# A change to a kernel

A Trainium2 kernel in raw Bass. Each change is traced through the code before it is run; then its result is given, and at the end why.

## The inputs

From the reference program:

~~~python
kernel_name = 'mk_adaln_attn_ffn_d1_seqx_r4_3b4c06'
~~~

The reference program's inputs, by name, type and shape:

~~~text
x: float32 [32, 64, 1024]
itok_B_0_2: int32 [32]
itok_B_0_7: int32 [32]
L0_cond_W: float32 [1024, 1024]
L0_cond_lora_A: float32 [5, 1024, 32]
L0_cond_lora_B_w: float32 [1024, 32]
L0_attn_w_qkv: float32 [1536, 1024]
L0_attn_b_qkv: float32 [1536]
L0_attn_w_o: float32 [1024, 1024]
L0_attn_b_o: float32 [1024]
L0_cond2_W: float32 [1024, 1024]
L0_cond2_Wr: float32 [8, 1024]
L0_cond2_A: float32 [8, 16, 1024]
L0_cond2_B: float32 [8, 1024, 16]
L0_ffn_W_base: float32 [1024, 1024]
L0_ffn_b_base: float32 [1024]
L0_ffn_W_router: float32 [8, 1024]
L0_ffn_A: float32 [8, 16, 1024]
L0_ffn_B: float32 [8, 1024, 16]
~~~

## The kernel

This version passes the check below. Parts that the changes do not touch are left out, as marked.

~~~python
import numpy as np
import concourse.bass as bass
from concourse import mybir
from collections import namedtuple
from contextlib import ExitStack
F32 = mybir.dt.float32
F32R = mybir.dt.float32r
BF16 = mybir.dt.bfloat16
I32 = mybir.dt.int32
ALU = mybir.AluOpType
ACT = mybir.ActivationFunctionType
AX = mybir.AxisListType
P = 128
BATCH, SEQ, D = 32, 64, 1024
TOK = BATCH * SEQ
UNITS = TOK // P
BPU = P // SEQ
KT = D // P
HEADS, KVH, HD = 32, 8, 32
GRP = HEADS // KVH
# ... lines 21 to 23 left out
BANK = 512
NCH = QKV // BANK
# ... lines 26 to 28 left out
GATED = EXP + ERS
FOUT = D + GATED
FCOLS = FOUT + GATED
FCH = 256
# ... lines 33 to 36 left out
HALF = KT // 2
def need(engine, semaphore, value):
    if isinstance(value, int) and value <= 0:
        return
    engine.wait_ge(semaphore, value)
Programs = namedtuple("Programs", "sync scalar gpsimd vector tensor")
def build(nc, a):
    with ExitStack() as ctx:
        names = {}
        def sem(name):
            if name not in names:
                names[name] = ctx.enter_context(nc.semaphore(name))
            return names[name]
        a = dict(a, attn=nc.dram_tensor("attn_scratch", (UNITS, P, KT * P), F32, kind="Internal").ap())
        psum = ctx.enter_context(nc.psum_tensor("psum", [P, 8, BANK], F32))
        with ExitStack() as shared:
            _, lb1_h = (shared.enter_context(nc.sbuf_tensor(n, shape, dt)) for n, shape, dt in (
                ("slots_0_1", [P, 2, D], F32), ("lb_h", [P, KT, P], F32R)))
        ring = ctx.enter_context(nc.sbuf_tensor("ring", [P, 4, D], F32))
        with ExitStack() as shared:
            _, x1, x1_out, a_raw, index = (shared.enter_context(nc.sbuf_tensor(n, shape, dt)) for n, shape, dt in (
                ("x_place", [P, 2, D], F32), ("x1", [P, D], F32), ("x1_out", [P, D], F32),
                ("a_raw", [P, BPU, KT, LR], F32), ("index", [1, BATCH], I32)))
        with ExitStack() as shared:
            _, wo_raw = (shared.enter_context(nc.sbuf_tensor(n, shape, F32)) for n, shape in (
                ("c_h_place", [P, 4, D]), ("wo_raw", [P, 2, D])))
        c = ctx.enter_context(nc.sbuf_tensor("c_high_low", [P, 2, 2, KT, FCH], F32R))
        c_h, c_l = c[:, 0, :, :, :], c[:, 1, :, :, :]
        with ExitStack() as second:
            fold2 = fold_ffn(nc, a, sem, second, psum, ring, c, wo_raw)
            forward, begin_forward, first_weights = feed_forward(nc, a, sem, second, psum, ring, c_h, c_l, wo_raw, x1, x1_out, fold2)
# ... lines 68 to 74 stand in the diff
            def _(sp):
                for stage in (folding1, attend, folding2, forward):
                    stage.sync(sp)
            @block.scalar
            def _(act):
                for stage in (folding1, attend, folding2, forward):
                    stage.scalar(act)
            @block.gpsimd
            def _(pool):
                for stage in (folding1, attend, folding2, forward):
                    stage.gpsimd(pool)
            @block.vector
            def _(dve):
                for stage in (folding1, attend, folding2, forward):
                    stage.vector(dve)
            @block.tensor
            def _(pe):
                for stage in (folding1, attend, folding2, forward):
                    stage.tensor(pe)
def halves(c, b):
    flat = c[:, b, :, :].rearrange("p k c -> p (k c)")
    return flat[:, 0:D], flat[:, D:2 * D]
def by_tile(flat):
    return flat.rearrange("p (k t) -> p k t", k=KT)
class Fold:
# ... lines 100 to 102 left out
    FIRST = 4
    def __init__(self, sem, tag, psum, ring, c, odd, w_dram, c_dram, lb_dram, last_width,
                 w_raw, w_h, w_l, lb_h, lb_l, out_h, out_l, lora_h, lora_l, sums=None):
        self.psum, self.ring, self.c, self.c_h, self.c_l, self.odd = psum, ring, c, c[:, 0, :, :, :], c[:, 1, :, :, :], odd
        self.w_dram, self.c_dram, self.lb_dram, self.last_width = w_dram, c_dram, lb_dram, last_width
        self.w_raw, self.w_h, self.w_l, self.lb_h, self.lb_l = w_raw, w_h, w_l, lb_h, lb_l
        self.out_h, self.out_l, self.lora_h, self.lora_l = out_h, out_l, lora_h, lora_l
        self.chunks = c_dram.shape[0]
        self.sums = sums
        if sums is not None:
# ... lines 113 to 118 left out
        self.w_loaded = [sem(f"{tag}_w_loaded{k}") for k in range(KT)]
        self.w_high, self.w_low = sem(f"{tag}_w_high"), sem(f"{tag}_w_low")
        self.chunk_loaded = [sem(f"{tag}_chunk_loaded{h}") for h in range(2)]
        self.chunk_high, self.chunk_low = sem(f"{tag}_chunk_high"), sem(f"{tag}_chunk_low")
# ... lines 123 to 134 left out
    def buffer(self, e):
        return (e + self.odd) % 2
    def half(self, h):
        return slice(h * HALF, (h + 1) * HALF)
    def raw_chunk(self, h):
        return self.ring[:, h, :].rearrange("p (k c) -> p k c", k=HALF)
    def first_ps(self, i):
        return self.psum[:, i % self.FIRST, i // self.FIRST * FCH:(i // self.FIRST + 1) * FCH] if i < KT else self.psum[:, self.FIRST, 0:FCH]
# ... lines 143 to 146 left out
    def load_chunk(self, sp, ch, h):
        sp.dma_start(self.raw_chunk(h), self.c_dram[bass.ds(ch, 1), :, self.half(h), :].rearrange("o p k c -> (o p) k c")).then_inc(self.chunk_loaded[h], 16)
    def load_next_chunk(self, sp, ch):
        for h in range(2):
            sp.wait_ge(self.chunk_low, 2 * ch - 1 + h)
            self.load_chunk(sp, ch, h)
    def load_w(self, sp, k):
        sp.dma_start(self.w_raw[k], self.w_dram[:, k, :]).then_inc(self.w_loaded[k], 16)
    def load_lora(self, sp):
        sp.dma_start(self.lb_raw, self.lb_dram).then_inc(self.lb_loaded, 16)
    def high_half(self, act, ch, e, h):
        act.wait_ge(self.chunk_loaded[h], 16 * (ch + 1))
        act.activation(self.c_h[:, self.buffer(e), self.half(h), :], self.raw_chunk(h), ACT.Copy).then_inc(self.chunk_high, 1)
# ... lines 160 to 162 left out
    def high_w(self, act, k):
        act.wait_ge(self.w_loaded[k], 16)
        act.activation(self.w_h[:, k, :], self.w_raw[k], ACT.Copy).then_inc(self.w_high, 1)
    def high_lora(self, act):
        act.wait_ge(self.lb_loaded, 16)
        act.wait_ge(self.w_low, KT)
# ... lines 169 to 171 left out
    def high_out(self, act, i, j, e, width, src):
        dst = self.out_h(i, j, e, width) if i < KT else self.lora_h(j, e, width)
        act.activation(dst, src, ACT.Copy).then_inc(self.out_high, 1)
    def copy_side(self, act, ch, e, i, width):
# ... lines 176 to 178 left out
        act.activation(self.sums[:, i % self.GROUP, 0:width], self.tile_ps(e, i, 2 * width)[:, width:2 * width], ACT.Copy).then_inc(self.copied, 1)
    def high_first(self, act):
        for i in range(self.TILES):
            act.wait_ge(self.done, i + 1 + (self.FIRST if i < self.FIRST else 0))
            if self.FIRST <= i < KT:
                act.wait_ge(self.out_low, i - self.FIRST + 1)
# ... lines 185 to 205 left out
    def low_half(self, dve, ch, e, h):
        dve.wait_ge(self.chunk_high, 2 * ch + h + 1)
        high = self.c_h[:, self.buffer(e), self.half(h), :]
        dve.tensor_tensor(self.c_l[:, self.buffer(e), self.half(h), :], self.raw_chunk(h), high.bitcast(F32), ALU.subtract).then_inc(self.chunk_low, 1)
# ... lines 210 to 212 left out
    def low_lora(self, dve):
        dve.wait_ge(self.lb_high, 1)
        high = self.lb_h[:, :, 0:self.lr].bitcast(F32)
        if self.narrow:
            dve.tensor_copy(self.lb_l[:, :, 0:self.high_cols], self.lb_h[:, :, 0:self.high_cols].bitcast(F32))
            dve.memset(self.lb_l[:, :, self.high_cols:P].bitcast(F32), 0.0)
            low = self.lb_h[:, :, self.high_cols:P]
        else:
            low = self.lb_l[:, :, :]
        dve.tensor_tensor(low, self.lb_raw, high, ALU.subtract).then_inc(self.lb_low, 1)
    def low_out(self, dve, i, j, e, width, src):
        pairs = [(self.out_l(i, j, e, width), self.out_h(i, j, e, width), src)] if i < KT else self.lora_l(j, e, width, src)
        for lo, hi, part in pairs:
# ... lines 226 to 249 left out
    def low_w(self, dve, k):
        dve.wait_ge(self.w_high, k + 1)
        dve.tensor_tensor(self.w_l[:, k, :], self.w_raw[k], self.w_h[:, k, :].bitcast(F32), ALU.subtract).then_inc(self.w_low, 1)
    def products(self, pe, out, i, k, e, width, start, only=None, beside=False):
        cols = slice(i * P, (i + 1) * P)
        sh, sl = (self.w_h[:, k, cols], self.w_l[:, k, cols]) if i < KT else (self.lb_h[:, k, :], self.lb_l[:, k, :])
        ch, cl = (c[:, self.buffer(e), k, 0:width] for c in (self.c_h, self.c_l))
        if beside:
            both = self.c[:, :, self.buffer(e), k, 0:width]
            passes = ((sh, both, out), (sl, ch, out[:, 0:width]))
        elif i == KT and self.narrow:
            passes = ((sh, ch, out), (sl, cl, out))
        else:
            passes = ((sh, ch, out), (sh, cl, out), (sl, ch, out))
        for n in range(len(passes)) if only is None else (only,):
            stationary, moving, to = passes[n]
            mm = pe.matmul(to, stationary, moving, start=start and n == 0, stop=k == KT - 1 and n == len(passes) - 1, skip_group_check=True)
        if k == KT - 1 and n == len(passes) - 1:
            mm.then_inc(self.done, 1)
        return mm
    def first(self, pe, k):
        if k % HALF == 0:
            pe.wait_ge(self.chunk_low, k // HALF + 1)
        for n in range(3):
            if n == 0:
                pe.wait_ge(self.w_high, k + 1)
            elif n == 2:
                pe.wait_ge(self.w_low, k + 1)
            for i in range(KT):
                self.products(pe, self.first_ps(i), i, k, 0, FCH, k == 0 and i < self.FIRST, n)
    def first_lora(self, pe):
        pe.wait_ge(self.lb_low, 1)
        for k in range(KT):
            self.products(pe, self.first_ps(KT), KT, k, 0, FCH, k == 0)
    def later(self, pe):
        def step(j, e, width, last):
            ch = 2 * j + e
            for g in range(0, self.TILES, self.GROUP):
                for k in range(KT):
                    if g == 0 and k % HALF == 0:
                        pe.wait_ge(self.chunk_low, 2 * ch + k // HALF + 1)
                    for i in range(g, g + self.GROUP):
                        if k == 0 and not (isinstance(ch, int) and ch == 1 and g == 0):
                            pe.wait_ge(self.out_low, ch * self.TILES + i + 1 - 2 * self.GROUP)
                        beside = last and self.sums is not None
                        mm = self.products(pe, self.tile_ps(e, i, 2 * width if beside else width), i, k, e, width, k == 0, beside=beside)
                    if last and g + self.GROUP == self.TILES and k < KT - 1:
                        mm.then_inc(self.w_free, 1)
        self.later_chunks(pe, step)
def fold_qkv(nc, a, sem, keep, psum, ring, c, lb_h):
    def sb(name, shape, dt=F32R, stack=keep):
        return stack.enter_context(nc.sbuf_tensor(name, shape, dt))
    with nc.sbuf_tensor("w_raw", [P, KT, D], F32) as raw:
        w_raw = [raw[:, k, :] for k in range(KT)]
    chunks = QKV // FCH
    p1_h, p1_l = sb("p1_h", [P, chunks - 1, KT, FCH]), sb("p1_l", [P, chunks - 1, KT, FCH])
    end_h, end_l = sb("end_h", [P, KT, FCH + BPU * LR]), sb("end_l", [P, KT, FCH + BPU * LR])
    pb = sb("pb", [P, QKV])
    with ExitStack() as st:
        w_h, w_l = sb("w_h", [P, KT, D], stack=st), sb("w_l", [P, KT, D], stack=st)
        lb_l = sb("lb_l", [P, KT, P], stack=st)
    def part(p1, end):
        def columns(i, j, e, w):
            if isinstance(j, int) and 2 * j + e == chunks - 1:
                return end[:, i, 0:w]
            return p1[:, bass.ds(2 * j + e, 1), i, :].rearrange("p o c -> p (o c)")
        return columns
    def up(j, e, w):
        return pb[:, bass.ds((2 * j + e) * FCH, w)]
    def low_rows(j, e, w, src):
        r = slice(LR, 2 * LR)
        out = up(j, e, w)[r]
        return [(out, out, src[r])]
    fold = Fold(sem, "f1", psum, ring, c, 0, a["w_cond"], a["wqkv_t"], a["lora_b"], FCH,
# ... lines 324 to 343 stand in the diff
        fold.high_first(act)
        fold.high_later(act, begin_next)
# ... lines 346 to 361 stand in the diff
    return Programs(sync, scalar, gpsimd, vector, tensor)
def load_unit(sp, sem, a, ring, u, half):
    cols = slice(half * HALF * P, (half + 1) * HALF * P)
    sp.dma_start(ring[:, 3, cols], a["x_t"][bass.ds(u, 1), :, half * HALF:(half + 1) * HALF, :]
                 .rearrange("o p k t -> (o p) (k t)")).then_inc(sem(f"x_in{half}"), 16)
def attention(nc, a, sem, keep, psum, ring, c_h, c_l, a_raw, index, fold1, fold2):
    def sb(name, shape, dt=F32):
        return keep.enter_context(nc.sbuf_tensor(name, shape, dt))
    w_h, w_l, pb = fold1.weights_h, fold1.weights_l, fold1.pb
    x_raw = by_tile(ring[:, 3, :])
    x_h, x_l = (by_tile(part) for part in halves(c_h, 0))
    a_h, a_l = (w[1][:, :, FCH:FCH + BPU * LR] for w in (w_h, w_l))
    low4 = sb("low4", [P, 4, LR])
    lows = sb("lows", [P, P], F32R)
    qkv = sb("qkv", [P, QKV])
    b_bc = sb("b_bc", [P, QKV])
# ... lines 378 to 393 left out
    mask_r = sb("mask_r", [P, BANK], BF16)
    mask_f = prob[:, 0, :, :, :].rearrange("p g c k -> p (g c k)")
    out = [psum[:, n, :].rearrange("p (o c) -> p o c", o=2) for n in range(2)] + [psum[:, 2, 0:FCH], psum[:, 3, 0:FCH]]
    down_ps = psum[:, 3, FCH:FCH + BPU * LR]
# ... lines 398 to 412 left out
        sem(n) for n in ("s_done", "s_max", "s_sub", "s_exp", "s_sum", "s_inv", "s_norm"))
# ... lines 414 to 436 left out
    def sync(sp):
# ... lines 438 to 446 left out
        def step(u, main, score, value, nxt):
# ... lines 448 to 451 left out
            if score and not value:
                sp.wait_ge(fold2.chunk_low, 2)
                for k in range(fold2.early):
                    fold2.load_w(sp, k)
            if score and not main:
                sp.wait_ge(half_done, 2 * UNITS)
                for k in range(fold2.early, KT):
                    fold2.load_w(sp, k)
                sp.wait_ge(x_low, 2 * UNITS)
                fold2.load_lora(sp)
                sp.wait_ge(fold2.w_low, fold2.early)
# ... lines 463 to 468 left out
        sp.wait_ge(fold1.lb_low, 1)
        for half in range(2):
            load_unit(sp, sem, a, ring, 0, half)
        sp.wait_ge(fold1.done, fold1.TILES * (fold1.chunks - 1))
# ... lines 473 to 475 left out
        sp.wait_ge(fold1.done, fold1.TILES * fold1.chunks)
# ... lines 477 to 481 left out
        sp.wait_ge(stored, 16 * UNITS)
    def high_x(act, u, half):
        act.wait_ge(x_in[half], 16 * (u + 1))
        need(act, half_done, 2 * u + half - 1)
        act.activation(x_h[:, ks(half), :], x_raw[:, ks(half), :], ACT.Copy).then_inc(x_high, 1)
    def high_a(act, u):
        act.wait_ge(a_in, 32 * (u + 1))
        need(act, low_done, u)
        act.activation(a_h[:, :, :].rearrange("p k (b r) -> p b k r", b=BPU), a_raw[:, :, :, :], ACT.Copy).then_inc(a_high, 1)
# ... lines 491 to 494 left out
    def scalar(act):
        def queries(v, turn, at, n0, n1):
            return act.activation(q_h[:, :, n0:n1, :].rearrange("p b n t -> p n b t"), q_ps(turn, at, n1 - n0), ACT.Copy)
        def values_out(w, b):
# ... lines 499 to 501 left out
            act.activation(attn[:, :, b, :], s_ps[:, b, :].rearrange("p (k t) -> p k t", k=KT), ACT.Copy).then_inc(pv_out, 1)
        def probs_high(w, b):
            act.wait_ge(pt_done, 2 * w + b + 1)
            act.activation(pt_h[:, :, :, :, :].rearrange("p q j g t -> p q (j g t)"), t_ps[:, :, :], ACT.Copy).then_inc(pt_high, 1)
# ... lines 506 to 514 left out
        def step(u, main, score, value, nxt):
# ... lines 516 to 518 left out
            if score:
                act.wait_ge(qkv_out, v + 1)
                act.activation(v_hl[:, 0, :, :, :, :].rearrange("p q j h d -> p (q j h d)"), qkv[:, QK:QKV], ACT.Copy).then_inc(v_high, 1)
# ... lines 522 to 535 left out
            if score:
                act.wait_ge(qk_t, 3 * v + 1)
                need(act, k_low, v)
                act.activation(keys[:, :], t_ps[:, 0, 0:QUADS * P], ACT.Copy).then_inc(k_out, 1)
# ... lines 540 to 543 left out
                for c in range(4):
                    act.activation(k_h[:, :, :, c, :].rearrange("p q b t -> p (q b) t"), k_tiles(), ACT.Copy, scale=hmask[:, c:c + 1]).then_inc(k_high, 1)
# ... lines 546 to 566 left out
            if main:
# ... lines 568 to 573 left out
                act.activation(lows[:, :], low_ps, ACT.Copy).then_inc(low_high, 1)
# ... lines 575 to 577 left out
            elif main:
                act.wait_ge(half_done, 2 * UNITS)
# ... lines 580 to 582 left out
        act.activation(mask_l[:, :], mask_f[:, BANK:BANK + P], ACT.Copy).then_inc(mask_ready, 1)
        fold2.high_chunk(act, 0, 0)
        steps(act, step)
    def gpsimd(pool):
        def split_x(u, half):
            pool.wait_ge(x_high, 2 * u + half + 1)
            pool.tensor_tensor(x_l[:, ks(half), :], x_raw[:, ks(half), :], x_h[:, ks(half), :].bitcast(F32), ALU.subtract).then_inc(x_low, 1)
        def split_a(u):
            pool.wait_ge(a_high, u + 1)
            pool.tensor_tensor(a_l[:, :, :].rearrange("p k (b r) -> p b k r", b=BPU), a_raw[:, :, :, :],
                               a_h[:, :, :].bitcast(F32).rearrange("p k (b r) -> p b k r", b=BPU), ALU.subtract).then_inc(a_low, 1)
# ... lines 594 to 598 left out
        def step(u, main, score, value, nxt):
            v = u - 1
            if score:
                pool.wait_ge(rot_re, v + 1)
                pool.tensor_tensor(roped[:, :, :, 0], roped[:, :, :, 0], rot_t[:, 0, :, :], ALU.subtract).then_inc(rotated, 1)
# ... lines 604 to 617 left out
        pool.wait_ge(fold1.done, fold1.TILES * fold1.chunks)
# ... lines 619 to 621 left out
    def vector(dve):
        def rotate(v, part):
# ... lines 624 to 626 left out
            last.then_inc((rot_re, rot_im)[part], 1)
        def probs_low(w, b):
            dve.wait_ge(pt_high, 2 * w + b + 1)
            dve.tensor_tensor(pt_l[:, :, :, :, :].rearrange("p q j g t -> p q (j g t)"), t_ps[:, :, :],
                              pt_h[:, :, :, :, :].bitcast(F32).rearrange("p q j g t -> p q (j g t)"), ALU.subtract).then_inc(pt_low, 1)
        def queries(v, turn, at, n0, n1):
            dve.tensor_tensor(q_l[:, :, n0:n1, :].rearrange("p b n t -> p n b t"), q_ps(turn, at, n1 - n0),
                              q_h[:, :, n0:n1, :].bitcast(F32).rearrange("p b n t -> p n b t"), ALU.subtract).then_inc(qk_low, 1)
# ... lines 635 to 638 left out
        def inverse_sum(v, b, summed=False):
            dve.wait_ge(s_exp, 2 * v + b + 1)
            if not summed:
                dve.tensor_reduce(row(ssum, b), flat(b), AX.X, ALU.add).then_inc(s_sum, 1)
                dve.wait_ge(s_sum, UNITS + b if isinstance(v, int) and v == UNITS - 1 else v + 1)
            dve.reciprocal(row(sinv, b), row(ssum, b)).then_inc(s_inv, 1)
        def step(u, main, score, value, nxt):
# ... lines 646 to 650 left out
            if score:
# ... lines 652 to 658 left out
                dve.tensor_tensor(v_hl[:, 1, :, :, :, :].rearrange("p q j h d -> p (q j h d)"), qkv[:, QK:QKV],
                                  v_hl[:, 0, :, :, :, :].rearrange("p q j h d -> p (q j h d)").bitcast(F32), ALU.subtract).then_inc(v_low, 1)
# ... lines 661 to 673 left out
            if score:
# ... lines 675 to 694 left out
                scores = s_ps[:, :, :].rearrange("p g (c k) -> p (g c) k", k=SEQ)
                def less_max(b):
                    dve.wait_ge(s_done, 2 * v + b + 1)
                    dve.tensor_reduce(row(smax, b), scores, AX.X, ALU.max).then_inc(s_max, 1)
                    dve.wait_ge(s_max, 2 * v + b + 1)
                    dve.tensor_tensor(flat(b), scores, row(smax, b).unsqueeze(2).to_broadcast([P, 2 * KVH, SEQ]), ALU.subtract).then_inc(s_sub, 1)
# ... lines 701 to 711 left out
            if main:
                dve.wait_ge(low_high, u + 1)
                rows = slice(2 * LR, 3 * LR)
                dve.tensor_tensor(lows[rows, :], low_ps[rows, :], lows[rows, :].bitcast(F32), ALU.subtract).then_inc(low_ready, 1)
# ... lines 716 to 719 left out
                for n in range(NCH):
                    dve.wait_ge(qkv_done, NCH * u + n + 1)
                    to, bias = (t[:, n * BANK:(n + 1) * BANK].rearrange("p (o c) -> p o c", o=2) for t in (qkv, b_bc))
                    dve.tensor_tensor(to, out[n] if n < NCH - 1 else psum[:, 2:4, 0:FCH], bias, ALU.add).then_inc(bank_out if n < NCH - 1 else qkv_out, 1)
        fold2.low_chunk(dve, 0, 0)
        steps(dve, step)
    def tensor(pe):
# ... lines 727 to 738 left out
        def project(u, k, part):
            if k % HALF == 0 and part == 0:
                pe.wait_ge(x_low, 2 * u + k // HALF + 1)
            if k == 0 and part == 0:
                pe.wait_ge(a_low, u + 1)
            if isinstance(u, int) and u == 0 and part == 0:
                pe.wait_ge(fold1.out_low, (fold1.chunks - 1) * fold1.TILES + max(k + 1, 2 * fold1.GROUP))
            for n, p in parts(k)[part]:
                first = k == 0 and p == 0
# ... lines 748 to 753 left out
                mm = pe.matmul(to, sx[:, k, :], moving(w, n, k), start=first, stop=False, skip_group_check=True)
                if k == KT - 1 and n == 3 and p == len(PASSES) - 1:
                    mm.then_inc(low_done, 1)
            if k == KT - 1 and part == 0:
                transpose_down(u)
            if k % HALF == HALF - 1 and part == len(PASSES) - 1:
                mm.then_inc(half_done, 1)
        def transpose_qk(v, turns):
# ... lines 762 to 765 left out
            for turn in turns:
# ... lines 767 to 769 left out
                for at, n in enumerate(tiles):
                    col = (QUADS * GRP + int(n[1]) if isinstance(n, str) else n) * P
                    mm = pe.transpose(t_ps[:, to, at * P:(at + 1) * P], flat[:, col:col + P], ident[:, :])
                mm.then_inc(qk_t, 1)
        def scores(v, b):
# ... lines 775 to 780 left out
            for g in range(2):
                pe.matmul(s_ps[:, g, :], mask_l[:, :], mask_r[:, :], start=True, stop=False)
                for q in range(QUADS):
                    o = s_ps[:, g, q * 4 * SEQ:(q + 1) * 4 * SEQ]
                    cols = slice(q * GRP + 2 * g, q * GRP + 2 * g + 2)
                    for n, (qq, kk) in enumerate(((q_h, k_h), (q_h, k_l), (q_l, k_h))):
                        mm = pe.matmul(o, qq[:, b, cols, :].rearrange("p g t -> p (g t)"), kk[:, q, b, :, :].rearrange("p c t -> p (c t)"),
                                       start=False, stop=q == QUADS - 1 and n == 2)
            mm.then_inc(s_done, 1)
        def transpose_p(v, b):
# ... lines 791 to 793 left out
            for q in range(QUADS):
                for j in range(2):
                    for g in range(2):
                        at = (j * 2 + g) * P
                        c = q * 4 + j * 2
                        mm = pe.transpose(t_ps[:, q, at:at + P], prob[:, b, g, c:c + 2, :].rearrange("p c k -> p (c k)"), ident[:, :])
            mm.then_inc(pt_done, 1)
        def attend(v, b):
# ... lines 802 to 807 left out
            for vv, pp in ((vb_h, pt_h), (vb_l, pt_h), (vb_h, pt_l)):
                if pp is pt_l:
                    pe.wait_ge(pt_low, 2 * v + b + 1)
                for q in range(QUADS):
                    for j in range(2):
                        mm = pe.matmul(s_ps[:, b, q * 4 * SEQ:(q + 1) * 4 * SEQ], vv[:, b, q, j, :, :].rearrange("p c d -> p (c d)"),
                                       pp[:, q, j, :, :].rearrange("p g t -> p (g t)"), start=n == 0, stop=pp is pt_l and j == 1, skip_group_check=True)
                        n += 1
            mm.then_inc(pv_done, 1)
        def transpose_down(u):
            if isinstance(u, int) and u == 0:
                pe.wait_ge(const_in, 16 * len(consts))
                pe.wait_ge(mask_ready, 1)
                pe.wait_ge(fold1.out_low, fold1.chunks * fold1.TILES)
            pe.wait_ge(low_copied, u + 1)
            pe.transpose(low_ps, low4[:, :, :].rearrange("p n r -> p (n r)"), ident[:, :]).then_inc(low_t, 1)
        def up(u):
            pe.wait_ge(low_ready, u + 1)
            for n in range(4):
                cols = pb[:, n * BANK:(n + 1) * BANK].rearrange("p (o c) -> p o c", o=2) if n < 2 else pb[:, (n + 2) * FCH:(n + 3) * FCH]
                mm = pe.matmul(out[n], lows[:, :], cols, start=False, stop=True, skip_group_check=True)
                if n != 2:
                    mm.then_inc(qkv_done, 1)
# ... lines 831 to 836 stand in the diff
            fold2.first(pe, KT - 2)
            attend(v, 0)
            fold2.first(pe, KT - 1)
            transpose_p(v, 1)
            pe.wait_ge(pv_out, 2 * v + 1)
            fold2.first_lora(pe)
            attend(v, 1)
        def step(u, main, score, value, nxt):
            if not main and not score:
                last_values()
# ... lines 847 to 853 stand in the diff
                        project(u, k, part)
                if not main and k < KT - 2:
                    if k == 0:
                        pe.wait_ge(qkv_out, UNITS)
                    fold2.first(pe, k)
            if main:
                up(u)
        steps(pe, step)
        pe.wait_ge(pv_out, 2 * UNITS)
    return Programs(sync, scalar, gpsimd, vector, tensor), begin
def fold_ffn(nc, a, sem, keep, psum, ring, c, wo_raw):
    def sb(name, shape, dt=F32R):
        return keep.enter_context(nc.sbuf_tensor(name, shape, dt))
    early = [wo_raw[:, 1, :], ring[:, 0, :], ring[:, 1, :]]
    with nc.sbuf_tensor("w2_raw", [P, KT - len(early), D], F32) as raw:
        w_raw = early + [raw[:, k, :] for k in range(KT - len(early))]
    g_h, g_l = sb("g_h", [P, FOUT]), sb("g_l", [P, FOUT])
    lb_h, lb_l = sb("lb2_h", [P, KT, P]), sb("lb2_l", [P, KT, P])
    spare = sb("spare", [P, (KT - 1) * D - 2 * FOUT - 2 * KT * P], F32)
    sums, spare = spare[:, 0:Fold.GROUP * GATED].rearrange("p (n c) -> p n c", c=GATED), spare[:, Fold.GROUP * GATED:]
    w_h, w_l = sb("w2_h", [P, KT, D]), sb("w2_l", [P, KT, D])
    fr_h, fr_l = sb("fr_h", [P, KT, FCOLS]), sb("fr_l", [P, KT, FCOLS])
    def part(fr):
        return lambda i, j, e, w: fr[:, i, bass.ds((2 * j + e) * FCH, w)] if w == FCH else fr[:, i, FOUT:FCOLS]
    def up(g):
        return lambda j, e, w: g[:, bass.ds((2 * j + e) * FCH, w)]
    fold = Fold(sem, "f2", psum, ring, c, 1, a["w_2"], a["last_t"], a["b2_up"], GATED,
                w_raw, w_h, w_l, lb_h, lb_l, part(fr_h), part(fr_l), up(g_h),
                lambda j, e, w, src: [(up(g_l)(j, e, w), up(g_h)(j, e, w), src)], sums)
    fold.fr_h, fold.fr_l, fold.g_h, fold.g_l, fold.spare, fold.early = fr_h, fr_l, g_h, g_l, spare, len(early)
    return fold
def folding_ffn(fold, begin_next, first_weights):
    def sync(sp):
        def step(j, e, width, last):
            if j > 0:
                fold.load_next_chunk(sp, 2 * j + e)
        fold.later_chunks(sp, step)
    def scalar(act):
        fold.high_first(act)
        fold.high_later(act, begin_next, lambda: first_weights[0](act))
# ... lines 894 to 913 left out
def load_attn(sp, sem, a, ring, u, half):
    cols = slice(half * HALF * P, (half + 1) * HALF * P)
    sp.dma_start(ring[:, 3, cols], a["attn"][bass.ds(u, 1), :, cols].rearrange("o p c -> (o p) c")).then_inc(sem(f"at_in{half}"), 16)
def load_tokens(sp, sem, a, ring, u):
    sp.dma_start(ring[:, 2, :], a["x_tok"][bass.ds(u, 1), :, :].rearrange("o p d -> (o p) d")).then_inc(sem("xt_in"), 16)
def feed_forward(nc, a, sem, keep, psum, ring, c_h, c_l, wo_raw, x1, x1_out, fold2):
    def sb(name, shape, dt=F32):
        return keep.enter_context(nc.sbuf_tensor(name, shape, dt))
# ... lines 922 to 928 left out
    fr_h, fr_l, g_h, g_l = fold2.fr_h, fold2.fr_l, fold2.g_h, fold2.g_l
# ... lines 930 to 934 left out
    x1t_h, x1t_l = (by_tile(part) for part in halves(c_l, 1))
    bo_bc, bb_bc = take(D), take(D)
    ident = take(P)
    before = take(EXP, EXP)
# ... lines 939 to 947 left out
    b_ps = psum[:, 0:3, :]
# ... lines 949 to 952 left out
    w_high, w_low = sem("w4_high"), sem("w4_low")
# ... lines 954 to 956 left out
    x1_ready, x1_t, x1_high, x1_low, x1_biased = (sem(n) for n in ("x1_ready", "x1_t", "x1_high", "x1_low", "x1_biased"))
    lang_step, f_done, up_done, base_done = sem("lang_step"), sem("f_done"), sem("up_done"), sem("base_done")
    route_step, route_exp = sem("route_step"), sem("route_exp")
    z_t, z_high, z_low = sem("z_t"), sem("z_high"), sem("z_low")
    out_ready, out_stored = sem("out_ready"), sem("out_stored")
    FIRST = 4
    ROUTE_STEPS = 13
# ... lines 964 to 967 left out
    weights += [(fr_h[:, ks, D:FOUT], fr_l[:, ks, D:FOUT]) for ks in (slice(0, HALF), slice(HALF, KT))] + [(bf_h[:, :], bf_l[:, :])]
    def steps(engine, step):
        step(0, True, False, True)
        with engine.Fori(1, UNITS - 1) as u:
            step(u, True, True, True)
        step(UNITS - 1, True, True, False)
        step(UNITS, False, True, False)
    def ks(half):
        return slice(half * HALF, (half + 1) * HALF)
    def sync(sp):
# ... lines 978 to 981 left out
        sp.wait_ge(fold2.w_low, KT)
        for dst, src in consts:
            sp.dma_start(dst, src).then_inc(consts_in, 16)
        for n in range(WEIGHTS):
            at, times = weight_slot(n)
            if n < 2:
                sp.wait_ge(fold2.done, fold2.TILES * (fold2.chunks - 1))
            elif n < 4:
                sp.wait_ge(fold2.chunk_low, 2 * fold2.chunks - 3 + n)
            else:
                sp.wait_ge(w_low, n - 3 if n < KT else n - 1)
            dst, src = weight_piece(ring, wo_raw, a, n)
            sp.dma_start(dst, src).then_inc(w_in[at], 16)
        def step(u, main, gating, nxt):
            v = u - 1
            if nxt:
                for half in range(2):
                    sp.wait_ge(at_low, 2 * u + half + 1)
# ... lines 1000 to 1010 stand in the diff
        act.activation(at_h[:, ks(half), :], at_raw[:, ks(half), :], ACT.Copy).then_inc(at_high, 1)
    def high_weight(act, n):
        at, times = weight_slot(n)
        act.wait_ge(w_in[at], 16 * times)
        act.activation(weights[n][0], weight_piece(ring, wo_raw, a, n)[0], ACT.Copy).then_inc(w_high, 1)
    def low_weight(dve, n):
        dve.wait_ge(w_high, n + 1)
        dve.tensor_tensor(weights[n][1], weight_piece(ring, wo_raw, a, n)[0], weights[n][0].bitcast(F32), ALU.subtract).then_inc(w_low, 1)
    def high_first(act):
        for n in range(FIRST):
            act.wait_ge(fold2.w_free, n + 1)
            high_weight(act, n)
    def low_first(dve):
        for n in range(FIRST):
            low_weight(dve, n)
# ... lines 1026 to 1028 left out
    def scalar(act):
        def gated(v, r):
            act.wait_ge(route_step, (v * 2 + r) * ROUTE_STEPS + 3)
            act.activation(ex[:, :], ex[:, :], ACT.Exp).then_inc(route_exp, 1)
            act.wait_ge(z_t, 2 * v + r + 1)
            act.activation(zt_h[:, :], z_ps[:, 0:P], ACT.Copy).then_inc(z_high, 1)
        def step(u, main, gating, nxt):
            v = u - 1
            if gating:
                gated(v, 0)
                gated(v, 1)
            if main:
                for half in range(2):
                    act.wait_ge(x1_t, 2 * u + half + 1)
                    act.activation(x1t_h[:, ks(half), :].rearrange("p k t -> p (k t)"), x_ps[:, half, :], ACT.Copy).then_inc(x1_high, 1)
                    if not gating:
                        high_weight(act, KT + half)
                if not gating:
                    high_weight(act, WEIGHTS - 1)
            if nxt:
                high_attn(act, u + 1, 0)
                high_attn(act, u + 1, 1)
        for n in range(FIRST, KT):
            high_weight(act, n)
        steps(act, step)
    def gpsimd(pool):
        def split_attn(u, half):
            pool.wait_ge(at_high, 2 * u + half + 1)
            pool.tensor_tensor(at_l[:, ks(half), :], at_raw[:, ks(half), :], at_h[:, ks(half), :].bitcast(F32), ALU.subtract).then_inc(at_low, 1)
# ... lines 1058 to 1060 left out
        def step(u, main, gating, nxt):
            if main:
                pool.wait_ge(x1_ready, 2 * u + 2)
                need(pool, out_stored, 16 * u)
                pool.tensor_tensor(x1_out[:, :], x1[:, :], bb_bc[:, :], ALU.add).then_inc(x1_biased, 1)
# ... lines 1066 to 1074 left out
    def vector(dve):
# ... lines 1076 to 1078 left out
        dve.tensor_tensor(lang_bias[:, :, :], experts[:, :].unsqueeze(1).to_broadcast([P, UNITS, EXP]),
                          lang_f[:, :].unsqueeze(2).to_broadcast([P, UNITS, EXP]), ALU.is_equal).then_inc(lang_step, 1)
# ... lines 1081 to 1085 left out
        def route(v, r):
            steps_before = (v * 2 + r) * ROUTE_STEPS
            count = [0]
            def link(instruction):
                count[0] += 1
                instruction.then_inc(route_step, 1)
                dve.wait_ge(route_step, steps_before + count[0])
            at = r * GATED
            logits, down = b_ps[:, 2, at:at + EXP], b_ps[:, 2, at + EXP:at + GATED]
            if r == 0:
                dve.wait_ge(f_done, v + 1)
# ... lines 1097 to 1118 left out
            dve.tensor_tensor(zt_l[:, :], z_ps[:, 0:P], zt_h[:, :].bitcast(F32), ALU.subtract).then_inc(z_low, 1)
        def residual(u, half):
# ... lines 1121 to 1125 left out
            cols = slice(half * BANK, (half + 1) * BANK)
            dve.tensor_tensor(x1[:, cols], w_ps[:, half, :], x_raw[:, cols], ALU.add).then_inc(x1_ready, 1)
        def split_x1(u, half):
            dve.wait_ge(x1_high, 2 * u + half + 1)
            dve.tensor_tensor(x1t_l[:, ks(half), :].rearrange("p k t -> p (k t)"), x_ps[:, half, :],
                              x1t_h[:, ks(half), :].rearrange("p k t -> p (k t)").bitcast(F32), ALU.subtract).then_inc(x1_low, 1)
        def step(u, main, gating, nxt):
            v = u - 1
            if gating:
                route(v, 0)
            if main:
                residual(u, 0)
            if gating:
                route(v, 1)
            if main:
                split_x1(u, 0)
                residual(u, 1)
                if not gating:
                    low_weight(dve, KT)
            if gating:
                dve.wait_ge(x1_biased, v + 1)
                for n in range(2):
                    cols = slice(n * BANK, (n + 1) * BANK)
                    dve.wait_ge(base_done, 2 * v + n + 1)
                    dve.tensor_tensor(x1_out[:, cols], b_ps[:, n, :], x1_out[:, cols], ALU.add).then_inc(out_ready, 1)
            if main:
                split_x1(u, 1)
            if main and not gating:
                for n in range(KT + 1, WEIGHTS):
                    low_weight(dve, n)
        steps(dve, step)
    def tensor(pe):
        def project(u, n, k):
            if n == 0 and k % HALF == 0:
                pe.wait_ge(at_low, 2 * u + k // HALF + 1)
            if n == 0 and isinstance(u, int) and u == 0:
                pe.wait_ge(w_low, k + 1)
            if k == 0:
                need(pe, x1_ready, 2 * u - 1 + n)
            for s, w in ((at_h, wo_h), (at_h, wo_l), (at_l, wo_h)):
                mm = pe.matmul(w_ps[:, n, :], s[:, k, :], w[:, k, n * BANK:(n + 1) * BANK],
                               start=k == 0 and s is at_h and w is wo_h, stop=k == KT - 1 and s is at_l)
            if k == KT - 1:
                mm.then_inc(wo_done, 1)
        def transpose_z(v, r):
# ... lines 1171 to 1179 stand in the diff
                    mm = pe.matmul(o, s[:, :], w[:, cols], start=False, stop=n == 2 and s is zt_l, skip_group_check=n == 2)
                if n == 2:
                    mm.then_inc(up_done, 1)
        def last_up(v):
            pe.wait_ge(z_low, 2 * v + 2)
            for n in range(2):
                for s, w in ((zt_h, bf_h), (zt_h, bf_l), (zt_l, bf_h)):
                    mm = pe.matmul(b_ps[:, n, :], s[:, :], w[:, n * BANK:(n + 1) * BANK], start=False, stop=s is zt_l)
                mm.then_inc(base_done, 1)
        def transpose_x1(u, half):
            pe.wait_ge(x1_ready, 2 * u + half + 1)
            need(pe, x1_low, 2 * u - 1 + half)
            for k in range(half * HALF, (half + 1) * HALF):
# ... lines 1193 to 1222 stand in the diff
                if main:
                    project(u, 0, k)
                    if not gating and k < HALF:
                        project(u, 1, k)
            if gating:
                second_up(v)
            for k in range(KT):
                if k == 6:
                    if gating:
                        transpose_z(v, 1)
                    if main:
                        transpose_x1(u, 0)
                if main and (gating or k >= HALF):
                    project(u, 1, k)
            if gating:
                last_up(v)
            if main:
# ... lines 1240 to 1246 stand in the diff
def kernel(**inputs):
    import concourse.bacc as bacc
    from concourse.bass_utils import run_bass_kernel_spmd
    arrays = layout({k: np.asarray(v) for k, v in inputs.items()})
    nc = bacc.Bacc("TRN2", target_bir_lowering=False, num_devices=1, dynamic_dma_scratch_size=1024)
    tensors = {n: nc.dram_tensor(f"in_{n}", v.shape, mybir.dt.from_np(v.dtype), kind="ExternalInput").ap() for n, v in arrays.items()}
    tensors["out"] = nc.dram_tensor("out", (UNITS, P, D), F32, kind="ExternalOutput").ap()
    build(nc, tensors)
    r = run_bass_kernel_spmd(nc, [{f"in_{n}": v for n, v in arrays.items()}], core_ids=[0])
    return r.results[0]["out"].reshape(BATCH, SEQ, D)
def layout(x):
    def by_k(w):
        return w.reshape(KT, P, -1).transpose(1, 0, 2)
    def heads_first(w):
        w = w.reshape(QUADS, 4, GRP, HD, -1)
        return w.transpose(0, 2, 1, 3, 4).reshape(HEADS * HD, -1)
    tok = x["x"].reshape(UNITS, P, D)
# ... lines 1264 to 1267 left out
    last = np.concatenate([x["L0_ffn_W_base"], x["L0_ffn_W_router"], x["L0_ffn_A"].reshape(ERS, D)])
    gate2 = np.concatenate([x["L0_cond2_Wr"], x["L0_cond2_A"].reshape(ERS, D)])
# ... lines 1270 to 1277 left out
    part = np.arange(P)
    out = {
        "x_t": tok.reshape(UNITS, P, KT, P).transpose(0, 3, 2, 1),
        "x_tok": tok,
        "labeler": x["itok_B_0_2"].reshape(1, BATCH),
        "language": x["itok_B_0_7"].reshape(UNITS, BPU).T,
        "w_cond": by_k(x["L0_cond_W"]),
        "wqkv_t": by_k(w_qkv.T).reshape(P, KT, QKV // FCH, FCH).transpose(2, 0, 1, 3),
# ... lines 1286 to 1306 left out
~~~

## The check

Each version is built for the chip and then run in the instruction-level simulator with its race detector on. The run must end, and the outputs must be finite and agree with the reference within bounds. A version can fail by a data race, a semaphore race, a deadlock, NaN or inf, wrong values, a read of memory that it has not written, or a refusal by the build. The simulator fills memory that was never written with NaN and refuses most reads of bytes that still belong to an earlier tile. The race detector takes semaphore waits and drains, with what follows from them, as order. Queue order serves between TensorE's matmuls and transposes, except in the row-tile case below; on another engine it does not order a compute instruction's write after an earlier compute instruction's read, whatever the distance. It also counts as data races, when nothing orders them, two engines on one PSUM bank and 32-partition quadrant, reads included; two matmuls from different row tiles of one tiling mode into one bank and quadrant; and two Pool instructions in which different Q7 cores both read or both write the same 16 partitions, the cores being counted from each operand's start partition. A wait on an engine's compute instruction covers its earlier compute instructions. Most reads of SBUF or PSUM bytes last written under another tensor's name are refused, padding included.

## Change 1, to the kernel above

~~~diff
--- before.py
+++ after.py
@@ -68,7 +68,7 @@
         with ExitStack() as first:
             fold1 = fold_qkv(nc, a, sem, first, psum, ring, c, lb1_h)
             attend, begin_attend = attention(nc, a, sem, first, psum, ring, c_h, c_l, a_raw, index, fold1, fold2)
-        folding1 = folding_qkv(fold1, begin_attend)
+        folding1 = folding_qkv(fold1, sem, begin_attend)
         folding2 = folding_ffn(fold2, begin_forward, first_weights)
         with nc.Block() as block:
             @block.sync
@@ -324,20 +324,37 @@
                 w_raw, w_h, w_l, lb_h, lb_l, part(p1_h, end_h), part(p1_l, end_l), up, low_rows)
     fold.weights_h, fold.weights_l, fold.pb = (p1_h, end_h), (p1_l, end_l), pb
     return fold
-def folding_qkv(fold, begin_next):
+def folding_qkv(fold, sem, begin_next):
+    lead_in, lead_high, lead_low = sem("f1_lead_in"), sem("f1_lead_high"), sem("f1_lead_low")
+    w0_in, w0_high = sem("f1_w0_in"), sem("f1_w0_high")
+    raw, high, low = fold.raw_chunk(0), fold.c_h[:, fold.buffer(0), 0:HALF, :], fold.c_l[:, fold.buffer(0), 0:HALF, :]
+    left, right = slice(0, BANK), slice(BANK, D)
     def sync(sp):
-        for k in range(KT):
-            if k < 2:
-                fold.load_chunk(sp, 0, k)
+        source = fold.c_dram[0, :, 0:HALF, :]
+        sp.dma_start(raw[:, 0:1, :], source[:, 0:1, :]).then_inc(lead_in, 16)
+        sp.dma_start(fold.w_raw[0][:, left], fold.w_dram[:, 0, left]).then_inc(w0_in, 16)
+        sp.dma_start(fold.w_raw[0][:, right], fold.w_dram[:, 0, right]).then_inc(fold.w_loaded[0], 16)
+        sp.dma_start(raw[:, 1:HALF, :], source[:, 1:HALF, :]).then_inc(fold.chunk_loaded[0], 16)
+        for k in range(1, KT):
+            if k == 2:
+                fold.load_chunk(sp, 0, 1)
             fold.load_w(sp, k)
         fold.load_lora(sp)
         def step(j, e, width, last):
             fold.load_next_chunk(sp, 2 * j + e)
         fold.later_chunks(sp, step)
     def scalar(act):
-        for k in range(KT):
-            if k < 2:
-                fold.high_half(act, 0, 0, k)
+        act.wait_ge(lead_in, 16)
+        act.activation(high[:, 0:1, :], raw[:, 0:1, :], ACT.Copy).then_inc(lead_high, 1)
+        act.wait_ge(w0_in, 16)
+        act.activation(fold.w_h[:, 0, left], fold.w_raw[0][:, left], ACT.Copy).then_inc(w0_high, 1)
+        act.wait_ge(fold.w_loaded[0], 16)
+        act.activation(fold.w_h[:, 0, right], fold.w_raw[0][:, right], ACT.Copy).then_inc(fold.w_high, 1)
+        act.wait_ge(fold.chunk_loaded[0], 16)
+        act.activation(high[:, 1:HALF, :], raw[:, 1:HALF, :], ACT.Copy).then_inc(fold.chunk_high, 1)
+        for k in range(1, KT):
+            if k == 2:
+                fold.high_half(act, 0, 0, 1)
             fold.high_w(act, k)
         fold.high_chunk(act, 1, 1)
         fold.high_lora(act)
@@ -346,16 +363,35 @@
     def gpsimd(pool):
         pass
     def vector(dve):
-        for k in range(KT):
-            if k < 2:
-                fold.low_half(dve, 0, 0, k)
+        dve.wait_ge(lead_high, 1)
+        dve.tensor_tensor(low[:, 0:1, :], raw[:, 0:1, :], high[:, 0:1, :].bitcast(F32), ALU.subtract).then_inc(lead_low, 1)
+        fold.low_w(dve, 0)
+        dve.wait_ge(fold.chunk_high, 1)
+        dve.tensor_tensor(low[:, 1:HALF, :], raw[:, 1:HALF, :], high[:, 1:HALF, :].bitcast(F32), ALU.subtract).then_inc(fold.chunk_low, 1)
+        for k in range(1, KT):
+            if k == 2:
+                fold.low_half(dve, 0, 0, 1)
             fold.low_w(dve, k)
         fold.low_chunk(dve, 1, 1)
         fold.low_lora(dve)
         fold.low_first(dve)
         fold.low_later(dve)
+    def lead(pe):
+        pe.wait_ge(lead_high, 1)
+        pe.wait_ge(w0_high, 1)
+        for n in range(3):
+            if n == 1:
+                pe.wait_ge(lead_low, 1)
+            elif n == 2:
+                pe.wait_ge(fold.w_low, 1)
+            for i in range(KT):
+                if n == 0 and i == KT // 2:
+                    pe.wait_ge(fold.w_high, 1)
+                fold.products(pe, fold.first_ps(i), i, 0, 0, FCH, i < fold.FIRST, n)
+        pe.wait_ge(fold.chunk_low, 1)
     def tensor(pe):
-        for k in range(KT):
+        lead(pe)
+        for k in range(1, KT):
             fold.first(pe, k)
         fold.first_lora(pe)
         fold.later(pe)
@@ -831,6 +867,8 @@
         BESIDE = {(0, 0): [(transpose_p, 2, 0)], (1, 0): [(attend, 2, 0), (transpose_p, 2, 1)],
                   (2, 1): [(attend, 2, 1), (transpose_qk, 1, (0, 1))], (3, 1): [(transpose_qk, 1, (2,))],
                   (4, 0): [(scores, 1, 0)], (5, 1): [(scores, 1, 1)]}
+        BESIDE_FIRST = {(3, 1): [(transpose_qk, 1, (0, 1))], (4, 1): [(transpose_qk, 1, (2,))],
+                        (5, 0): [(scores, 1, 0)], (6, 1): [(scores, 1, 1)]}
         def last_values():
             v = UNITS - 1
             transpose_p(v, 0)
@@ -847,7 +885,7 @@
                 return
             for k in range(KT):
                 for part in range(3):
-                    for what, back, which in BESIDE.get((k, part), []):
+                    for what, back, which in (BESIDE_FIRST if score and not value else BESIDE).get((k, part), []):
                         if (back == 1 and score) or (back == 2 and value):
                             what(u - back, which)
                     if main:
@@ -1000,11 +1038,16 @@
                     load_attn(sp, sem, a, ring, u + 1, half)
                 sp.wait_ge(x1_ready, 2 * u + 2)
                 load_tokens(sp, sem, a, ring, u + 1)
-            if gating:
+            if gating and main:
                 sp.wait_ge(out_ready, 2 * v + 2)
                 sp.dma_start(a["out"][bass.ds(v, 1), :, :].rearrange("o p d -> (o p) d"), x1_out[:, :]).then_inc(out_stored, 16)
+            elif gating:
+                for n in range(2):
+                    cols = slice(n * BANK, (n + 1) * BANK)
+                    sp.wait_ge(out_ready, 2 * v + n + 1)
+                    sp.dma_start(a["out"][v, :, cols], x1_out[:, cols]).then_inc(out_stored, 16)
         steps(sp, step)
-        sp.wait_ge(out_stored, 16 * UNITS)
+        sp.wait_ge(out_stored, 16 * (UNITS + 1))
     def high_attn(act, u, half):
         act.wait_ge(at_in[half], 16 * (u + 1))
         need(act, wo_done, 2 * u)
@@ -1171,9 +1214,9 @@
             pe.wait_ge(route_step, (v * 2 + r + 1) * ROUTE_STEPS)
             need(pe, z_low, 2 * v + r)
             pe.transpose(z_ps[:, 0:P], z[:, :, :].rearrange("p e r -> p (e r)"), ident[:, :]).then_inc(z_t, 1)
-        def second_up(v):
+        def second_up(v, banks=(2, 0, 1)):
             pe.wait_ge(z_low, 2 * v + 1)
-            for n in (2, 0, 1):
+            for n in banks:
                 cols = slice(n * BANK, min((n + 1) * BANK, FOUT))
                 o = b_ps[:, 2, GATED:2 * GATED] if n == 2 else b_ps[:, n, :]
                 for s, w in ((zt_h, g_h), (zt_h, g_l), (zt_l, g_h)):
@@ -1193,30 +1236,55 @@
                 at = (k % HALF) * P
                 mm = pe.transpose(x_ps[:, half, at:at + P], x1[:, k * P:(k + 1) * P], ident[:, :])
             mm.then_inc(x1_t, 1)
+        def piece(u, n, k):
+            for s, w in ((x1t_h, fr_h), (x1t_h, fr_l), (x1t_l, fr_h)):
+                first = k == 0 and s is x1t_h and w is fr_h
+                if first and n < 2:
+                    need(pe, out_ready, 2 * u - 1 + n)
+                cols = slice(n * BANK, min((n + 1) * BANK, FCOLS))
+                mm = pe.matmul(b_ps[:, n, 0:cols.stop - cols.start], s[:, k, :], w[:, k, cols],
+                               start=first, stop=n == 2 and k == KT - 1 and s is x1t_l)
+            return mm
+        def forward_last(u):
+            need(pe, route_step, 2 * u * ROUTE_STEPS)
+            pe.wait_ge(x1_low, 2 * u + 1)
+            for n in (2, 0):
+                for k in range(HALF):
+                    piece(u, n, k)
+            pe.wait_ge(x1_low, 2 * u + 2)
+            for k in range(HALF, KT):
+                mm = piece(u, 2, k)
+            mm.then_inc(f_done, 1)
+            for k in range(HALF, KT):
+                piece(u, 0, k)
+            piece(u, 1, 0)
+            transpose_z(u, 0)
+            for k in range(1, HALF):
+                piece(u, 1, k)
+            second_up(u, (2,))
+            for k in range(HALF, KT):
+                piece(u, 1, k)
+            second_up(u, (0,))
+            transpose_z(u, 1)
+            second_up(u, (1,))
+            last_up(u)
         def forward(u):
             need(pe, route_step, 2 * u * ROUTE_STEPS)
-            def piece(n, k):
-                for s, w in ((x1t_h, fr_h), (x1t_h, fr_l), (x1t_l, fr_h)):
-                    first = k == 0 and s is x1t_h and w is fr_h
-                    if first and n < 2:
-                        need(pe, out_ready, 2 * u - 1 + n)
-                    cols = slice(n * BANK, min((n + 1) * BANK, FCOLS))
-                    mm = pe.matmul(b_ps[:, n, 0:cols.stop - cols.start], s[:, k, :], w[:, k, cols],
-                                   start=first, stop=n == 2 and k == KT - 1 and s is x1t_l)
-                return mm
             for half in range(2):
                 pe.wait_ge(x1_low, 2 * u + half + 1)
                 if isinstance(u, int) and u == 0:
                     pe.wait_ge(w_low, KT + half + 1)
                 for k in range(half * HALF, (half + 1) * HALF):
-                    mm = piece(2, k)
+                    mm = piece(u, 2, k)
                 if half == 1:
                     mm.then_inc(f_done, 1)
                 for n in range(2):
                     for k in range(half * HALF, (half + 1) * HALF):
-                        piece(n, k)
+                        piece(u, n, k)
         def step(u, main, gating, nxt):
             v = u - 1
+            if not main:
+                return
             for k in range(KT):
                 if gating and k == 6:
                     transpose_z(v, 0)
@@ -1240,7 +1308,10 @@
                 transpose_x1(u, 1)
                 if isinstance(u, int) and u == 0:
                     pe.wait_ge(fold2.out_low, fold2.chunks * fold2.TILES)
-                forward(u)
+                if nxt:
+                    forward(u)
+                else:
+                    forward_last(u)
         pe.wait_ge(consts_in, 16 * len(consts))
         steps(pe, step)
     return Programs(sync, scalar, gpsimd, vector, tensor), begin, (high_first, low_first)
~~~

### Trace

1. Hunks in order.
- `build`: `folding_qkv` gains the argument `sem`.
- `folding_qkv`: five new semaphores. The first chunk half is split into k=0 and k=1..3, and weight row block 0 into columns 0:512 and 512:1024. ACT, DVE and PE leads follow. Touches ring slot 0, `c_h`, `c_l`, `w_raw`, `w_h`, `w_l` and PSUM banks 0-3.
- `attention.tensor`: `BESIDE_FIRST` moves the unit-0 query/key transposes and scores to later k.
- `feed_forward.sync`: the last unit is stored in two halves, and the final wait becomes 16*(UNITS+1).
- `second_up` takes `banks`.
- `piece` is hoisted and `forward_last` added, with `step` returning when not `main`. Touches `b_ps` banks 0-2, `z_ps`, `zt_h`, `zt_l`, and semaphores `z_t`, `z_low`, `f_done`, `up_done`, `base_done`.

2. Lead loads. `raw[:, 0:1, :]` posts `lead_in` 16, and `raw[:, 1:HALF, :]` posts `chunk_loaded[0]` 16. Weight columns 0:512 post `w0_in` and columns 512:1024 post `w_loaded[0]`. Each semaphore has one DMA in flight, so 16 means landed, as the Trainium skill's DMA page requires. Later `high_half` waits of 16*(ch+1) still count correctly, because only one increment of 16 went to `chunk_loaded[0]` for chunk 0.

3. Lead on ACT and DVE. ACT issues lead high, w left, w right (`w_high` 1), rest of the half (`chunk_high` 1), then k=1, the second half (`chunk_high` 2), and k=2 onward. DVE waits `lead_high` 1 and writes low k=0, then `low_w(0)` waits `w_high` 1, then `chunk_high` 1 leads to `chunk_low` 1. `low_half(…,1)` waits `chunk_high` 2. Could DVE read the left columns too early? `w_high` 1 comes from a later ACT instruction, and a wait covers the earlier ones. SP overwrites ring slot 0 for chunk 1 after `chunk_low` 1, which follows both reads on DVE and, through them, on ACT.

4. Lead on PE. n=0, i=0..3 read `w_h` columns 0:512, covered by `w0_high`. At i=4 the wait `w_high` 1 stands before columns 512:1024 are read. n=1 reads `c_l` k=0 after `lead_low`; n=2 reads `w_l` after `w_low` 1. Start flags: i<4 and n==0 clear banks 0-3, then i=4..7 fall into the second halves with clear bits and overwrite. k=1..3 come after `chunk_low` 1, and `first(4)` waits `chunk_low` 2. Nothing missing here.

5. `BESIDE_FIRST`, unit u=1 (score, not value). Order on PE stays transposes (0,1), transpose 2, scores 0, scores 1, each once, at (3,1), (4,1), (5,0), (6,1). All lie before the transpose of lows at k=7 and before `up(1)`. The inner waits of `transpose_qk` and `scores` are left out, but they are tied to v rather than to k, and the relative order of the calls is kept. The printed lines give no cycle.

6. Output store. For v=0..14 there is one store each, so `out_stored` reaches 240. Pool at u=15 waits 16*15=240. Could a half store of v=15 fill that count? Those wait `out_ready` 31 and 32, which follow `x1_biased` 16, which Pool posts after its wait. So no. The last total is 240+32=272=16*17, matching the new wait. Half 0 reads columns 0:512 of `x1_out` while DVE writes 512:1024, which are disjoint.

7. `forward_last(15)`, PSUM side. Bank 2 start comes after `route_step` 390, which closes the routes of unit 14. Bank 0 start waits `out_ready` 29 and bank 1 start waits 30, so the drain of unit 14 is done. After `f_done` 16, DVE reads bank 2 in `route(15,0)` while PE writes banks 0 and 1, different banks. `second_up(u,(2,))` waits `z_low` 31, posted by DVE after those reads. `up_done` then comes from the n==2 branch only, once. DVE reads bank 0 after `base_done` 31, when PE has only bank 1 left. No collision found.

8. Does PE in step 15 wait on anything that needs PE in a later step? `transpose_z(15,0)` needs `route_step` 403, which needs `f_done` 16, posted earlier. `transpose_z(15,1)` needs `route_step` 416 and `z_low` 31; route 1 depends on `up_done`, posted before `second_up(u,(0,))`. No deadlock.

9. `zt_h` across the two rounds. Its writer is ACT in `gated(v, r)`: `act.wait_ge(z_t, 2 * v + r + 1)` then `act.activation(zt_h[:, :], z_ps[:, 0:P], ACT.Copy)`. The same bytes serve r=0 and r=1. The readers on PE are `second_up` (round 0 content) and `last_up` (round 1 content). In the old step order, `second_up(v)` with all three banks preceded `transpose_z(v, 1)`, so `z_t` 2v+2 proved that every reading matmul was finished.
In `forward_last` the order is `second_up(u, (0,))`, `transpose_z(u, 1)`, `second_up(u, (1,))`, `last_up(u)`. With u=15, the transpose posts `z_t` 32. ACT in `gated(15, 1)` waits exactly `z_t` 32 and writes `zt_h`. PE's bank 1 pass still has matmuls with `zt_h`, `zt_h`, `zt_l` as the stationary operand, issued after the transpose.

10. Is there another order between them? The PE wait in `second_up` is `z_low` 2*15+1=31, already met. ACT's other wait, `route_step` (31)*13+3=406, comes from DVE in round 1 and depends on `up_done`, posted after the bank 2 pass; it does not cover the bank 1 pass. DVE writes `zt_l` after `z_high` for round 1, and that follows from `z_t` 32 too, so it can also overlap the read of `zt_l`. Nothing on PE after the transpose is waited on before either write.

11. The consequence is a write of `zt_h` on ACT against an unordered read on PE. If ACT won in time, bank 1 would get the round 1 down vector times `g_h`, a wrong value, but the unordered pair exists on every schedule.

12. Weighing. The lead, the reordered attention work, the split store and the PSUM banks close. The moved `second_up(u, (1,))` does not: it reads `zt_h` and `zt_l` behind the transpose whose semaphore releases their overwrite. The forecast is a data race in SBUF, ahead of any value error.

Verdict before the run: it fails with a data race (chance of passing: 4 in 100).

### Result

The version failed with a data race.

~~~text
RaceCondition: Single-core race (core 0)
WRITE(lb2_h) without proper synchronization with prior op READ(lb2_h) which is PE instruction #7433, but this WRITE is only synchronized with PE instructions through #7431.
Prior Instruction I-5917 :  PE Matmult out=[dt.float32@psum_set+512:[[4096, 128], [1, 512]]] in=[dt.float32r@g_l_set+512:[[1160, 128], [1, 512]], dt.float32r@lb2_h_set:[[1024, 128], [1, 128]]] start_tensor_calc=False stop_tensor_calc=False tile_size=(128, 128) tile_position=(0, 0) 
Current Instruction I-1270 : ACT Activation wait:S[z_t]>=32 out=[dt.float32r@lb2_h_set:[[1024, 128], [1, 128]]] in=[dt.float32@psum_set+3584:[[4096, 128], [1, 128]], 0, 1, 0] func=ActivationFunctionType.Copy  update:S[z_high]++1
~~~

## Trying a fix

Step 9 found it: PE #7433 is the second bank 1 matmul, reading `lb2_h`, the bytes of `zt_h`, with `g_l`. ACT's `z_t` 32 orders only through #7431, the moved transpose. That bank 1 pass must precede `transpose_z(u, 1)`, which also protects `zt_l`.

~~~diff
--- before.py
+++ after.py
@@ -1265,7 +1265,6 @@
             for k in range(HALF, KT):
                 piece(u, 1, k)
-            second_up(u, (0,))
+            second_up(u, (0, 1))
             transpose_z(u, 1)
-            second_up(u, (1,))
             last_up(u)
         def forward(u):
~~~

All round 0 readers of `zt_h` and `zt_l` now stand before the transpose that posts `z_t` 32, so ACT's write and DVE's later write follow them. The matmul counts and increments stay the same. No wait cycle arises, because the bank 1 pass needs only `z_low` 31, already met. A fault later in the last unit, in the split store or the final drains, could still have been hidden, but the printed counts close. Chance of passing: 93 in 100.

The patched version passed the check.

The pass confirms that the order of `second_up(u, (0, 1))` before `transpose_z(u, 1)` is enough for this check; the patched version was not run on a chip. The patch cures the fault. It gives up the overlap of the round 1 transpose and split with the bank 1 pass. The other hunks stay and passed with it, though no run tested one alone.

## Why change 1 failed

The rule that decides the case comes from the check and the message together: a semaphore on a compute instruction covers that instruction and the engine's earlier compute instructions, never later ones. The kernel before the change was protected because `second_up(v)`, with all three banks, stood before `transpose_z(v, 1)`.

The Trainium skill's architecture overview says engines run in parallel and synchronize only through semaphores, so a chip could load the overwritten vector and give wrong sums (not run).

The trace in hindsight. Step 9 decided it, and step 10 ruled out another order on `zt_h`; both hold. Steps 5, 8 and 10 leaned in part on left-out lines: the inner waits of `transpose_qk` and `scores`, and where `route` waits on `up_done`. The patched version keeps the lead, `BESIDE_FIRST`, the split store and the rest of `forward_last`, so its pass settles the doubts of steps 5 and 8 for this check; the message settles that of step 10. Step 10 also named a possible overlap on `zt_l`. The message does not show it, and the patched version does not have it, because every round 0 read of `zt_l` now precedes the transpose.

To carry over. When matmuls are moved past an instruction whose semaphore releases another engine, list every operand that engine then overwrites and check that no moved matmul still reads the old contents, unless another wait orders the overwrite after that read.
